# Separate padding rows for the two halves of an expert tile in the scatter-add, and 512-column chunks for splitting the expert weights

A Trainium2 kernel in raw Bass, reviewed for correctness before it was run.

## The reference

~~~python
import numpy as np
import jax
import jax.numpy as jnp
def _softmax(x, axis=-1):
    return jax.nn.softmax(x, axis=axis)
def _gelu(x):
    return jax.nn.gelu(x, approximate=True)
def _silu(x):
    return jax.nn.silu(x)
def _sigmoid(x):
    return jax.nn.sigmoid(x)
def _layernorm(x, axis=-1, eps=1e-05):
    m = jnp.mean(x, axis=axis, keepdims=True)
    v = jnp.var(x, axis=axis, keepdims=True)
    return (x - m) / jnp.sqrt(v + eps)
def _scatter_add(tgt, idx, src, axis=0):
    return tgt.at[idx].add(src)
def _segment_sum(src, seg, n):
    return jax.ops.segment_sum(src, seg, n)
kernel_name = 'mk_gps_d1_gnn_r16_7db51c'
def setup_inputs(seed: int=0):
    np.random.seed(seed)
    _w = jnp.asarray
    def _rec_inputs():
        import jax
        import jax.numpy as jnp
        _gk = jax.random.key(seed)
        x = -0.0002117 + 1 * jax.random.normal(jax.random.fold_in(_gk, 1), (6250, 256), jnp.float32)
        src = jax.random.randint(jax.random.fold_in(_gk, 2), (100000,), 0, 6250, jnp.int32)
        dst = jnp.minimum((6250 * jax.random.uniform(jax.random.fold_in(_gk, 3), (100000,)) ** 2.0).astype(jnp.int32), 99999)
        _o = jnp.argsort(dst, stable=True)
        src = src[_o]
        dst = dst[_o]
        edge_weight = jax.random.uniform(jax.random.fold_in(_gk, 12), (100000,), jnp.float32, 0.0, 1)
        return (x, src, dst, edge_weight)
    x, src, dst, edge_weight = _rec_inputs()
    def _L0_gnn_setup():
        import jax, jax.numpy as jnp
        import numpy as np
        N_NODES = 6250
        N_EDGES = 100000
        IN_F = 256
        HID = 256
        OUT_F = 256
        BN_EPS = 1e-05
        def make_quaternion_mul(kernel):
            dim = kernel.shape[1] // 4
            r, i, j, k = jnp.split(kernel, 4, axis=1)
            r2 = jnp.concatenate([r, -i, -j, -k], axis=0)
            i2 = jnp.concatenate([i, r, -k, j], axis=0)
            j2 = jnp.concatenate([j, k, r, -i], axis=0)
            k2 = jnp.concatenate([k, -j, i, r], axis=0)
            return jnp.concatenate([r2, i2, j2, k2], axis=1)
        key = jax.random.key(seed)
        ks = jax.random.split(key, 6)
        x = jax.random.normal(ks[0], (N_NODES, IN_F), dtype=jnp.float32)
        rows = jax.random.randint(ks[1], (N_EDGES,), 0, N_NODES, dtype=jnp.int32)
        cols = jax.random.randint(ks[2], (N_EDGES,), 0, N_NODES, dtype=jnp.int32)
        edge_vals = jax.random.uniform(ks[3], (N_EDGES,), dtype=jnp.float32)
        stdv1 = np.sqrt(6.0 / (IN_F // 4 + HID))
        weight1 = jax.random.uniform(ks[4], (IN_F // 4, HID), dtype=jnp.float32, minval=-stdv1, maxval=stdv1)
        stdv2 = np.sqrt(6.0 / (HID // 4 + OUT_F))
        weight2 = jax.random.uniform(ks[5], (HID // 4, OUT_F), dtype=jnp.float32, minval=-stdv2, maxval=stdv2)
        gamma = jnp.ones((HID,), dtype=jnp.float32)
        beta = jnp.zeros((HID,), dtype=jnp.float32)
        return {'x': x, 'rows': rows, 'cols': cols, 'edge_vals': edge_vals, 'weight1': weight1, 'weight2': weight2, 'gamma': gamma, 'beta': beta}
    _L0_gnn_all = _L0_gnn_setup()
    _L0_gnn_in = {k: v for k, v in _L0_gnn_all.items() if k in ('weight1', 'weight2', 'gamma', 'beta')}
    del _L0_gnn_all
    def _L0_mix_setup():
        import jax, jax.numpy as jnp
        import numpy as np
        MIDC = 256
        HEADS = 8
        HEADC = MIDC // HEADS
        EPS = 1e-05
        def _ln(x, gamma, beta):
            mu = jnp.mean(x, axis=-1, keepdims=True)
            var = jnp.var(x, axis=-1, keepdims=True)
            return (x - mu) * jax.lax.rsqrt(var + EPS) * gamma + beta
        key = jax.random.key(seed)
        ks = jax.random.split(key, 8)
        B, HW, C = (8, 256, MIDC)
        s = 1.0 / np.sqrt(C)
        return {'x': jax.random.normal(ks[0], (B, HW, C), jnp.float32), 'w_qkv': jax.random.normal(ks[1], (C, 3 * C), jnp.float32) * s, 'b_qkv': jnp.zeros((3 * C,), jnp.float32), 'kln_g': jnp.ones((HEADC,), jnp.float32), 'kln_b': jnp.zeros((HEADC,), jnp.float32), 'vln_g': jnp.ones((HEADC,), jnp.float32), 'vln_b': jnp.zeros((HEADC,), jnp.float32), 'w1': jax.random.normal(ks[2], (C, C), jnp.float32) * s, 'b1': jnp.zeros((C,), jnp.float32), 'w2': jax.random.normal(ks[3], (C, C), jnp.float32) * s, 'b2': jnp.zeros((C,), jnp.float32)}
    _L0_mix_all = _L0_mix_setup()
    _L0_mix_in = {k: v for k, v in _L0_mix_all.items() if k in ('w_qkv', 'b_qkv', 'kln_g', 'kln_b', 'vln_g', 'vln_b', 'w1', 'b1', 'w2', 'b2')}
    del _L0_mix_all
    def _L0_ffn_setup():
        import jax, jax.numpy as jnp
        import numpy as np
        TOP_K = 2
        LN_EPS = 1e-05
        key = jax.random.key(seed)
        ks = jax.random.split(key, 8)
        B, S, D, E, H = (16, 1024, 256, 8, 1024)
        x = jax.random.normal(ks[0], (B, S, D), dtype=jnp.float32)
        Wr = jax.random.normal(ks[1], (D, E), dtype=jnp.float32) * 0.1
        br = jnp.zeros((E,), dtype=jnp.float32)
        ln_g = jnp.ones((E, D), dtype=jnp.float32)
        ln_b = jnp.zeros((E, D), dtype=jnp.float32)
        W1 = jax.random.normal(ks[2], (E, D, H), dtype=jnp.float32) * (1.0 / np.sqrt(D))
        b1 = jnp.zeros((E, H), dtype=jnp.float32)
        W2 = jax.random.normal(ks[3], (E, H, D), dtype=jnp.float32) * (1.0 / np.sqrt(H))
        b2 = jnp.zeros((E, D), dtype=jnp.float32)
        return {'x': x, 'Wr': Wr, 'br': br, 'ln_g': ln_g, 'ln_b': ln_b, 'W1': W1, 'b1': b1, 'W2': W2, 'b2': b2}
    _L0_ffn_all = _L0_ffn_setup()
    _L0_ffn_in = {k: v for k, v in _L0_ffn_all.items() if k in ('Wr', 'br', 'ln_g', 'ln_b', 'W1', 'b1', 'W2', 'b2')}
    del _L0_ffn_all
    return {'x': x, 'src': src, 'dst': dst, 'edge_weight': edge_weight, 'L0_gnn_weight1': _L0_gnn_in['weight1'], 'L0_gnn_weight2': _L0_gnn_in['weight2'], 'L0_gnn_gamma': _L0_gnn_in['gamma'], 'L0_gnn_beta': _L0_gnn_in['beta'], 'L0_mix_w_qkv': _L0_mix_in['w_qkv'], 'L0_mix_b_qkv': _L0_mix_in['b_qkv'], 'L0_mix_kln_g': _L0_mix_in['kln_g'], 'L0_mix_kln_b': _L0_mix_in['kln_b'], 'L0_mix_vln_g': _L0_mix_in['vln_g'], 'L0_mix_vln_b': _L0_mix_in['vln_b'], 'L0_mix_w1': _L0_mix_in['w1'], 'L0_mix_b1': _L0_mix_in['b1'], 'L0_mix_w2': _L0_mix_in['w2'], 'L0_mix_b2': _L0_mix_in['b2'], 'L0_ffn_Wr': _L0_ffn_in['Wr'], 'L0_ffn_br': _L0_ffn_in['br'], 'L0_ffn_ln_g': _L0_ffn_in['ln_g'], 'L0_ffn_ln_b': _L0_ffn_in['ln_b'], 'L0_ffn_W1': _L0_ffn_in['W1'], 'L0_ffn_b1': _L0_ffn_in['b1'], 'L0_ffn_W2': _L0_ffn_in['W2'], 'L0_ffn_b2': _L0_ffn_in['b2']}
def reference(x, src, dst, edge_weight, L0_gnn_weight1, L0_gnn_weight2, L0_gnn_gamma, L0_gnn_beta, L0_mix_w_qkv, L0_mix_b_qkv, L0_mix_kln_g, L0_mix_kln_b, L0_mix_vln_g, L0_mix_vln_b, L0_mix_w1, L0_mix_b1, L0_mix_w2, L0_mix_b2, L0_ffn_Wr, L0_ffn_br, L0_ffn_ln_g, L0_ffn_ln_b, L0_ffn_W1, L0_ffn_b1, L0_ffn_W2, L0_ffn_b2):
    import jax
    import jax.numpy as jnp
    def _L0_gnn_ref(x, rows, cols, edge_vals, weight1, weight2, gamma, beta):
        import jax, jax.numpy as jnp
        import numpy as np
        N_NODES = 6250
        N_EDGES = 100000
        IN_F = 256
        HID = 256
        OUT_F = 256
        BN_EPS = 1e-05
        def make_quaternion_mul(kernel):
            dim = kernel.shape[1] // 4
            r, i, j, k = jnp.split(kernel, 4, axis=1)
            r2 = jnp.concatenate([r, -i, -j, -k], axis=0)
            i2 = jnp.concatenate([i, r, -k, j], axis=0)
            j2 = jnp.concatenate([j, k, r, -i], axis=0)
            k2 = jnp.concatenate([k, -j, i, r], axis=0)
            return jnp.concatenate([r2, i2, j2, k2], axis=1)
        hamilton1 = make_quaternion_mul(weight1)
        hamilton2 = make_quaternion_mul(weight2)
        gathered = edge_vals[:, None] * x[cols]
        new_x = jax.ops.segment_sum(gathered, rows, num_segments=N_NODES)
        out1 = new_x @ hamilton1
        mean = jnp.mean(out1, axis=0)
        var = jnp.mean(jnp.square(out1 - mean), axis=0)
        out1 = (out1 - mean) * jax.lax.rsqrt(var + BN_EPS) * gamma + beta
        out1 = jnp.tanh(out1)
        return out1 @ hamilton2
    def _L0_mix_ref(x, w_qkv, b_qkv, kln_g, kln_b, vln_g, vln_b, w1, b1, w2, b2):
        import jax, jax.numpy as jnp
        import numpy as np
        MIDC = 256
        HEADS = 8
        HEADC = MIDC // HEADS
        EPS = 1e-05
        def _ln(x, gamma, beta):
            mu = jnp.mean(x, axis=-1, keepdims=True)
            var = jnp.var(x, axis=-1, keepdims=True)
            return (x - mu) * jax.lax.rsqrt(var + EPS) * gamma + beta
        B, HW, C = x.shape
        bias = x
        qkv = (x @ w_qkv + b_qkv).reshape(B, HW, HEADS, 3 * HEADC)
        qkv = qkv.transpose(0, 2, 1, 3)
        q, k, v = jnp.split(qkv, 3, axis=-1)
        k = _ln(k, kln_g, kln_b)
        v = _ln(v, vln_g, vln_b)
        kv = jnp.einsum('bhnd,bhne->bhde', k, v) / HW
        out = jnp.einsum('bhnd,bhde->bhne', q, kv)
        out = out.transpose(0, 2, 1, 3).reshape(B, HW, C)
        ret = out + bias
        h = jax.nn.gelu(ret @ w1 + b1, approximate=False)
        return h @ w2 + b2 + bias
    def _L0_ffn_ref(x, Wr, br, ln_g, ln_b, W1, b1, W2, b2):
        import jax, jax.numpy as jnp
        import numpy as np
        TOP_K = 2
        LN_EPS = 1e-05
        B, S, D = x.shape
        N = B * S
        xt = x.reshape(N, D)
        logits = xt @ Wr + br
        probs = jax.nn.softmax(logits, axis=-1)
        top_p, top_idx = jax.lax.top_k(probs, TOP_K)
        weights = top_p / top_p.sum(axis=-1, keepdims=True)
        mu = xt.mean(axis=-1, keepdims=True)
        var = ((xt - mu) ** 2).mean(axis=-1, keepdims=True)
        xn = (xt - mu) * jax.lax.rsqrt(var + LN_EPS)
        xe = xn[None, :, :] * ln_g[:, None, :] + ln_b[:, None, :]
        h = jax.nn.gelu(jnp.einsum('end,edh->enh', xe, W1) + b1[:, None, :], approximate=False)
        y = jnp.einsum('enh,ehd->end', h, W2) + b2[:, None, :]
        y_tok = jnp.transpose(y, (1, 0, 2))
        sel = jnp.take_along_axis(y_tok, top_idx[:, :, None], axis=1)
        out = (weights[:, :, None] * sel).sum(axis=1)
        return out.reshape(B, S, D)
    xn = _layernorm(x, axis=-1)
    x = x + _L0_gnn_ref(xn, src, dst, edge_weight, L0_gnn_weight1, L0_gnn_weight2, L0_gnn_gamma, L0_gnn_beta) + _L0_mix_ref(xn[None], L0_mix_w_qkv, L0_mix_b_qkv, L0_mix_kln_g, L0_mix_kln_b, L0_mix_vln_g, L0_mix_vln_b, L0_mix_w1, L0_mix_b1, L0_mix_w2, L0_mix_b2)[0]
    x = x + _L0_ffn_ref(_layernorm(x, axis=-1)[None], L0_ffn_Wr, L0_ffn_br, L0_ffn_ln_g, L0_ffn_ln_b, L0_ffn_W1, L0_ffn_b1, L0_ffn_W2, L0_ffn_b2)[0]
    return x
_drawn_inputs = setup_inputs
def setup_inputs(seed=0):
    import zlib
    import numpy as np
    out = dict(_drawn_inputs(seed))
    spreads = {'L0_gnn_gamma': (1.0, 0.2),
     'L0_gnn_beta': (0.0, 0.1),
     'L0_mix_b_qkv': (0.0, 0.1),
     'L0_mix_kln_g': (1.0, 0.2),
     'L0_mix_kln_b': (0.0, 0.306),
     'L0_mix_vln_g': (1.0, 0.2),
     'L0_mix_vln_b': (0.0, 0.282),
     'L0_mix_b1': (0.0, 0.1),
     'L0_mix_b2': (0.0, 0.1),
     'L0_ffn_br': (0.0, 0.1),
     'L0_ffn_ln_g': (1.0, 0.2),
     'L0_ffn_ln_b': (0.0, 0.348),
     'L0_ffn_b1': (0.0, 0.341),
     'L0_ffn_b2': (0.0, 0.1)}
    factors = {}
    for name, (base, spread) in spreads.items():
        noise = np.random.default_rng([zlib.crc32(name.encode()), seed]).standard_normal(out[name].shape)
        drawn = base * np.exp(spread * noise) if base else spread * noise
        out[name] = jnp.asarray(drawn.astype(out[name].dtype))
    for name, factor in factors.items():
        out[name] = (out[name] * factor).astype(out[name].dtype)
    return out
~~~

## The kernel before

This version failed with a data race:

~~~text
RaceCondition: Single-core race (core 0)
READ(sum_dram) without proper synchronization with prior op WRITE(sum_dram) that updates s_add to 336, but this READ only waited on s_add >= 320. Both are SDMA packets (numbered per (queue, engine) ring, over the whole run, in the order their producers registered them): prior is packet #828 on SWDGE queue 0 (qPoolDynamic) engine 2; current is packet #829 on SWDGE queue 0 (qPoolDynamic) engine 2: same ring (engine 2), but no packet from #828 up to (not including) #829 carries DMB, and a bit on the later packet itself orders nothing before it. Remedy: DMB on the earlier packet (or one between th [cut]
Prior Instruction I-51916 :  PL DMACopy out=[dt.float32@sum_dram_set:[[256, 6400], [1, 256]]] in=[dt.float32@node_set+3900:[[12544, 128], [1, 256]], dt.int32@small_set+510:[[714, 128], [1, 1]], R[Pool_last_index_51914]] queue=qPoolDynamic mode=Copy oob_is_err=True cce_op=AluOpType.add single_packet=False ant_dge_precooked=False  update:S[s_add]+=16
Current Instruction I-51920 :  PL DMACopy out=[dt.float32@sum_dram_set:[[256, 6400], [1, 256]]] in=[dt.float32@node_set+4156:[[12544, 128], [1, 256]], dt.int32@small_set+511:[[714, 128], [1, 1]], R[Pool_last_index_51918]] queue=qPoolDynamic mode=Copy oob_is_err=True cce_op=AluOpType.add single_packet=False ant_dge_precooked=False  update:S[s_add]+=16
~~~

Parts that the change does not touch are left out, as marked.

~~~python
from contextlib import ExitStack
import concourse.bass as bass
from concourse import mybir
P = 128
ALU = mybir.AluOpType
ACT = mybir.ActivationFunctionType
F32 = mybir.dt.float32
F32R = mybir.dt.float32r
BF16 = mybir.dt.bfloat16
I32 = mybir.dt.int32
U32 = mybir.dt.uint32
AX = mybir.AxisListType
EPS = 1e-5
N_ACC = 4
QUAD = 4
MIX_FIRST = 10
MIX_KV = 1.8
MIX_DENSE = 1.05
EARLY = 12
S_QUADS = 3
SLOTS = 256
class Steps:
# ... lines 23 to 29 left out
def gps_layer(nc, x, src, dst, ew, w_gnn1, w_gnn2, w_qkv, row_bkv, kv_ln, w_mix1, w_mix2, cols_mix,
              row_b2, w_router, row_br, w_up, w_down, cols_expert, row_be, out):
    N, D = x.shape
    E = src.shape[0]
    NX, _, H = w_up.shape
    NT = -(-N // P)
    NP_ = NT * P
    TAIL = N - (NT - 1) * P
    ET = -(-E // P)
    EG = -(-ET // P)
    E_TAIL = E - (ET - 1) * P
    KC = D // P
    HC = H // P
    HD = D // 8
    CH = 512
    NCH = -(-NP_ // CH)
    TRASH = NP_
    ACC_ROWS = NP_ + P
    MT = (NP_ * 2 + NX * (SLOTS - 1)) // SLOTS
    LISTS = MT * SLOTS // P
    DX = D + 4
    CT = 7
    G = NT // CT
    NQ = -(-ET // QUAD)
    Q4 = D // 4
    assert ACC_ROWS * D // P // 512 % 5 == 0
    assert ET % 2 == 0 and NT % CT == 0 and D == 2 * P and TRASH % 64 == 0 and LISTS <= P
    xn_dram = nc.dram_tensor("xn_dram", (NP_, D), F32, kind="Internal").ap()
    acc_dram = [nc.dram_tensor(f"acc{i}_dram", (ACC_ROWS, D), F32, kind="Internal").ap() for i in range(N_ACC)]
    xh_dram = nc.dram_tensor("xh_dram", (ACC_ROWS, DX), F32, kind="Internal").ap()
    sum_dram = nc.dram_tensor("sum_dram", (ACC_ROWS, D), F32, kind="Internal").ap()
    with ExitStack() as ctx:
        late = ctx.enter_context(ExitStack())
        def sem(name):
            return ctx.enter_context(nc.semaphore("s_" + name))
        def region(name, words, stack=ctx):
            t = stack.enter_context(nc.sbuf_tensor(name, [P, words], F32))
            at = [0]
            def carve(*shape, dtype=F32):
                n = 1
                for s in shape:
                    n *= s
                ap = t[:, at[0]:at[0] + n]
                at[0] += n
                assert at[0] <= words, (name, at[0], words)
                if dtype != F32:
                    ap = ap.bitcast(dtype)
                if len(shape) == 2:
                    ap = ap.rearrange("p (a b) -> p a b", a=shape[0])
                if len(shape) == 3:
                    ap = ap.rearrange("p (a b c) -> p a b c", a=shape[0], b=shape[1])
                return ap
            def again():
                at[0] = 0
            carve.again = again
            return carve
        bank = [ctx.enter_context(nc.psum_tensor(f"bank{i}", [P, 512], F32)) for i in range(8)]
# ... lines 87 to 100 left out
        ones = ctx.enter_context(nc.sbuf_tensor("ones", [P, P], F32))
        node = region("node", NT * D)
        X = node(NT, D)
# ... lines 104 to 124 left out
        S = third(S_QUADS * QUAD, P)
        OH = third(2 * QUAD, P)
        B = third(2 * QUAD, P)
        M = third(2 * QUAD, D)
# ... lines 129 to 144 left out
        KV = work(KC, P)
# ... lines 146 to 193 left out
        EDGES, WEIGHTS = 16 * 12, 16 * 7
# ... lines 195 to 208 left out
        KV_STEPS = 1 + 4 * NT + 2 + 1
# ... lines 210 to 234 left out
        USES = 3 * KC + 4
# ... lines 236 to 241 left out
        NEGATED = [(i, a, b) for i in range(2) for a in range(4) for b in range(4) if quat[a][b][1] < 0]
# ... lines 243 to 245 left out
        QE = QUAD * P
        q_full = E // QE
        def mix_tensor(e):
# ... lines 249 to 261 left out
            for t in range(NT):
# ... lines 263 to 266 left out
                if t == 0:
                    e.wait_ge(s_bias, 2)
                e.matmul(bank[5][:, :], ones_b, bkv_b, start=False, stop=True).then_inc(s_kvp, 1)
                yield
                yield
# ... lines 272 to 276 left out
            for g in range(2):
                e.wait_ge(s_svd, g + 1)
                if g == 0:
                    e.wait_ge(s_kvcp, NT)
                e.matmul(bank[5][:, g * P:(g + 1) * P], ones[:, :], kvd[:, 0:P], start=True, stop=True).then_inc(s_svp, 1)
                yield
            e.wait_ge(s_kvready, 1)
            for c in range(NCH):
# ... lines 285 to 295 left out
                for m in range(KC):
                    if n >= 3:
                        e.wait_ge(*mix_uses[n - 3])
                    e.wait_ge(s_mqa, KC * c + m + 1)
                    e.matmul(mix_bank(n)[:, 0:w], KV[:, m, :], qT[:, m, 0:w], start=True, stop=True).then_inc(s_mo, 1)
                    n += 1
                    yield
# ... lines 303 to 311 left out
                for j in range(w // P):
                    e.wait_ge(*mix_uses[n - 3])
                    e.wait_ge(s_mha, KC * c + KC)
                    for q in range(KC):
                        e.matmul(mix_bank(n)[:, 0:D], hT_mix[:, q, j * P:(j + 1) * P], Wm2[:, q, :], start=(q == 0), stop=False)
                    e.matmul(mix_bank(n)[:, 0:D], ones_b, b2_b, start=False, stop=True).then_inc(s_mfp, 1)
                    n += 1
                    if j % 2:
                        yield
        def tensor_edges(e):
# ... lines 322 to 329 left out
            e.wait_ge(s_diag, 2)
            e.matmul(bank[2][:, 0:2 * P], ones[:, :], diag.rearrange("p a b -> p (a b)"), start=True, stop=True).then_inc(s_diagp, 1)
            e.wait_ge(s_split, 1)
            for use in range(6):
# ... lines 334 to 341 left out
            e.wait_ge(s_miss, 1)
            e.matmul(bank[2][:, 0:1], ones[:, :], missed, start=True, stop=True).then_inc(s_missp, 1)
            def spread(q):
                if q >= 2:
# ... lines 346 to 387 left out
        def mix_vector(e):
            e.wait_ge(s_w, WEIGHTS)
            ring_waits(e)
            for row, row_b in ((bkv, bkv_b), (b2row, b2_b)):
# ... lines 392 to 403 left out
                e.scalar_tensor_tensor(out=row_b, in0=r, scalar=ident[:, 2:3], in1=row_b, op0=ALU.mult, op1=ALU.add).then_inc(s_bias, 1)
                e.wait_ge(s_bias, 1 if row is bkv else 2)
            yield
            d3 = kvd.rearrange("p (g d) -> p g d", d=HD)
# ... lines 408 to 439 left out
            for g in range(2):
                sums = kvar[:, 2 * g:2 * g + 2]
                R, T = kvs[:, g, 0:P], kvs[:, g, P:2 * P]
                vec.wait()
                vec.done(e.tensor_copy(sums, bank[6 + g][:, P:P + 2]))
                vec.wait()
                e.tensor_scalar(kvd[:, 0:P], ident, sums[:, 1:2], None, ALU.mult).then_inc(s_svd, 1)
                e.wait_ge(s_svp, g + 1)
                vec.done(e.tensor_tensor(heads4(R), heads4(bank[5][:, g * P:(g + 1) * P]), gv, ALU.mult))
# ... lines 449 to 487 left out
        def vector_edges(e):
            e.memset(ones[:, :], 1.0).then_inc(s_ones, 1)
            e.memset(zeros, 0.0).then_inc(s_zeros, 1)
            e.wait_ge(s_masks, 1)
            e.tensor_copy(ident_b, ident).then_inc(s_identb, 1)
# ... lines 493 to 495 left out
            for ap, v in ((raw_src, NP_ - 1), (raw_dst, N - 1), (raw_w, 0.0)):
                e.memset(ap[:, full, :], v).then_inc(s_epad, 1)
            e.memset(raw_dstq[:, 1, :], N - 1).then_inc(s_epad, 1)
            e.memset(bkv, 0.0).then_inc(s_wz, 1)
            e.memset(b2row, 0.0).then_inc(s_wz, 1)
            for c in range(G):
# ... lines 502 to 508 left out
                vec.wait()
                e.tensor_scalar(ve[:, a:b], mv[:, a:b, 1], EPS, None, ALU.add).then_inc(s_ve, 1)
                e.wait_ge(s_root, c + 1)
                e.reciprocal(rstd[:, a:b], ve[:, a:b]).then_inc(s_rstd, 1)
# ... lines 513 to 537 left out
            for h in range(2):
                e.tensor_scalar(diag[:, h, :], ident, least[:, h:h + 1], None, ALU.mult).then_inc(s_diag, 1)
            e.wait_ge(s_diagp, 1)
            e.tensor_copy(base_row, bank[2][:, 0:2 * P]).then_inc(s_base, 1)
# ... lines 542 to 563 left out
            def select(q):
# ... lines 565 to 569 left out
                e.tensor_tensor(S[:, at:at + n, :], bank[q % 2][:, 0:n * P].rearrange("p (a b) -> p a b", a=n),
                                src_c[:, lo:lo + n].unsqueeze(2).broadcast_to((P, n, P)), ALU.is_equal).then_inc(s_select, 1)
                if q >= 2:
                    e.wait_ge(s_bt, q - 1)
# ... lines 574 to 647 left out
        def scalar_edges(e):
            e.wait_ge(s_epad, 3)
            for ap, dram in ((raw_src, src), (raw_dst, dst), (raw_w, ew)):
                e.dma_start(ap[:, 0:full, :], dram[0:e_full].rearrange("(g t j) -> t g j", t=P, j=P)).then_inc(s_edges, 16)
                e.dma_start(ap[0:last_rows, full, :],
                            dram[e_full:e_full + last_rows * P].rearrange("(t j) -> t j", j=P)).then_inc(s_edges, 16)
# ... lines 654 to 701 left out
            for _ in mixer:
                pass
        def iota_mask(e, ap, op, step):
            return e.affine_select(out=ap, in_=ones[:, :], compare_op=op, fill=0.0, base=0,
                                   pattern=[[step, P]], channel_multiplier=-step)
        def gpsimd_edges(e):
            e.wait_ge(s_ones, 1)
            iota_mask(e, ident, ALU.is_equal, -1).then_inc(s_masks, 1)
            iota_mask(e, before, ALU.is_gt, 1).then_inc(s_masks, 1)
            iota_mask(e, after_, ALU.is_gt, -1).then_inc(s_masks, 1)
            e.iota(trash_col, [[0, 1]], base=TRASH, channel_multiplier=1,
                   allow_small_or_imprecise_dtypes=True).then_inc(s_masks, 1)
            e.iota(iota8, [[1, 8]], base=0, channel_multiplier=0, allow_small_or_imprecise_dtypes=True).then_inc(s_masks, 1)
            e.iota(iota_p, [[1, P]], base=0, channel_multiplier=0, allow_small_or_imprecise_dtypes=True).then_inc(s_masks, 1)
            for c in range(G):
                a, b = c * CT, (c + 1) * CT
                e.wait_ge(s_xn, b)
                e.tensor_tensor(X[:, a:b, :], X[:, a:b, :], xn_ring[:, c % 2], ALU.add).then_inc(s_xplus, 1)
            for q in range(NQ):
                e.wait_ge(s_idx, q + 1)
                for t in tiles(q):
# ... lines 723 to 728 left out
                    e.indirect_dma_start(acc_dram[i], bass.IndirectOffsetOnAxis(put_i[:, t:t + 1], 0), M[:, t % (2 * QUAD), :],
                                         None, compute_op=ALU.add).then_inc(s_put[i], 16)
        def sync_edges(e):
            xt = x[0:(NT - 1) * P, :].rearrange("(t p) d -> p t d", p=P)
# ... lines 733 to 737 left out
            PIECE = ACC_ROWS * D // P // 512 // 5
            def fill(n):
                i, j = n // 5, n % 5
                rows = acc_dram[i].rearrange("(p r) d -> p (r d)", p=P).rearrange("p (a b) -> p a b", b=512)
                e.dma_start(rows[:, j * PIECE:(j + 1) * PIECE, :],
                            zeros.unsqueeze(1).broadcast_to((P, PIECE, 512))).then_inc(s_acc0[i], 16)
            e.wait_ge(s_zeros, 1)
            for c in range(G):
# ... lines 746 to 789 left out
        with nc.Block() as block:
            @block.tensor
            def _(e):
                with if_missed(e):
                    def sum_missed(t):
# ... lines 795 to 798 left out
                        e.matmul(bank[3 + t % 2][:, 0:D], OH[:, t % 2, :], win[:, t % 3, :],
                                 start=True, stop=True).then_inc(second_sum, 1)
                    for t in range(ET):
                        if t >= 2:
# ... lines 803 to 811 left out
            def _(e):
                with if_missed(e):
                    e.tensor_scalar(far, dst_rel, float(P), None, ALU.is_ge).then_inc(second_table, 1)
                    e.wait_ge(second_table, 1)
                    e.scalar_tensor_tensor(out=far, in0=dst_rel, scalar=0.0, in1=far,
# ... lines 817 to 827 left out
                    for t in range(ET):
# ... lines 829 to 831 left out
                        e.tensor_scalar(OH[:, t % 2, :], bank[t % 2][:, 0:P], src_c[:, t:t + 1], missing[:, t:t + 1],
                                        ALU.is_equal, ALU.mult).then_inc(second_select, 1)
            @block.scalar
            def _(e):
# ... lines 836 to 843 left out
            def _(e):
                with if_missed(e):
                    def put_missed(t):
# ... lines 847 to 849 left out
                        e.indirect_dma_start(acc_dram[t % N_ACC], bass.IndirectOffsetOnAxis(put_i[:, t:t + 1], 0),
                                             M[:, QUAD + t % 2, :], None, compute_op=ALU.add).then_inc(added[t % N_ACC], 16)
                    e.wait_ge(second_table, 5)
                    for t in range(ET):
# ... lines 854 to 884 left out
        L = work(NT, NX)
# ... lines 886 to 905 left out
        tot = work(NX)
        toti = work(NX, dtype=I32)
        endf = work(NX)
        base = work(NX)
        tile_start = work(MT)
        tcmp = work(MT, NX)
        hot_lo = work(4, 2 * P // 2).bitcast(BF16).rearrange("p s (i n) -> p s i n", i=2)
        hot = work(4, 2 * LISTS // 2).bitcast(BF16).rearrange("p s (i n) -> p s i n", i=2)
        hot_hi = work(4, 4 * LISTS // 2).bitcast(BF16).rearrange("p s (i v n) -> p s i v n", i=2, v=2)
        iota_b = work(P // 2).bitcast(BF16)
        slot_f = work(LISTS)
        slot_t = work(LISTS)
        s_accl = [sem(f"accl{i}") for i in range(3)]
        s_accs, s_accp, s_newT, s_o1p, s_o1 = sem("accs"), sem("accp"), sem("newT"), sem("o1p"), sem("o1")
        s_bst, s_bnv, s_bnr, s_bn, s_tanh = sem("bst"), sem("bnv"), sem("bnr"), sem("bn"), sem("tanh")
        s_tok, s_brz, s_rw, s_xtra = sem("tok"), sem("brz"), sem("rw"), sem("xtra")
        s_o2p, s_x2, s_ve2, s_root2 = sem("o2p"), sem("xsum"), sem("ve2"), sem("root2")
        s_z, s_zp, s_zT, s_lg = sem("z"), sem("zp"), sem("zT"), sem("lg")
        s_L, s_sm, s_idf, s_exp = sem("L"), sem("sm"), sem("idf"), sem("exp")
        s_wgt, s_xh = sem("wgt"), sem("xh")
        s_sumd = sem("sumd")
        s_xhd = [sem(f"xhd{i}") for i in range(3)]
        s_flat, s_rank, s_tst, s_tex = sem("flat"), sem("rank"), sem("tst"), sem("tex")
        s_hot, s_hota, s_list = sem("hot"), sem("hota"), sem("list")
        s_slot = sem("slot")
        pairs = -(-NT // 2)
        def in_pair(u):
            return range(2 * u, min(2 * u + 2, NT))
        products = [[u // 2 - 1] if u % 2 == 0 and u else [] for u in range(pairs)]
        measures = [[u // 2 - 1] if u % 2 and u > 1 else [] for u in range(pairs)]
        def group(g):
            return range(g * CT, (g + 1) * CT)
        roots = [(1, 0), (1, 1)]
        for g in range(G):
            roots += [(2, g)] + ([(1, g + 2)] if g + 2 < G else [])
        def nth_root(norm, g):
            return roots.index((norm, g)) + 1
# ... lines 943 to 945 left out
        def tensor_nodes(e):
# ... lines 947 to 985 left out
            def logit(t):
# ... lines 987 to 991 left out
                for q in range(KC):
                    e.matmul(pl, zT[:, t % 2, q, :], Wr[:, q, :], start=(q == 0), stop=False)
                e.matmul(pl, ones[:, :], brow, start=False, stop=True).then_inc(s_lg, 1)
            for t in range(2 * CT):
                second_product(t)
# ... lines 997 to 1007 left out
            e.matmul(bank[0][:, 0:NT * NX], ones[:, :], flat, start=True, stop=True)
            e.matmul(bank[1][:, 0:NT * NX], before, flat, start=True, stop=True).then_inc(s_rank, 1)
            e.wait_ge(s_zT, NT)
            for t in range(NT):
# ... lines 1012 to 1018 left out
        def vector_nodes(e):
# ... lines 1020 to 1040 left out
            vec.wait()
            e.tensor_scalar(bsc, bmv[:, :, 1], EPS, None, ALU.add).then_inc(s_bnv, 1)
            e.wait_ge(s_bnr, 1)
            vec.done(e.reciprocal(bsc, bsc))
# ... lines 1045 to 1064 left out
            def norm_variance(a, b):
                vec.wait()
                e.tensor_scalar(ve[:, a:b], mv[:, a:b, 1], EPS, None, ALU.add).then_inc(s_ve2, 1)
            def norm_inverse(norm, g):
                a, b = g * CT, (g + 1) * CT
# ... lines 1070 to 1171 left out
            vec.wait()
            e.wait_ge(s_tst, 1)
            vec.done(e.tensor_tensor(tcmp, tile_start.unsqueeze(2).broadcast_to((P, MT, NX)),
                                     endf.unsqueeze(1).broadcast_to((P, MT, NX)), ALU.is_ge))
# ... lines 1176 to 1194 left out
            vec.wait()
            vec.done(e.tensor_scalar(pos_b, pos_i, 7, None, ALU.logical_shift_right))
            vec.wait()
            vec.done(e.tensor_copy(pos_hi, pos_b))
            vec.wait()
            vec.done(e.tensor_scalar(pos_b, pos_i, P - 1, None, ALU.bitwise_and))
            vec.wait()
            vec.done(e.tensor_copy(pos_lo, pos_b))
            vec.wait()
            for t in range(NT):
                s = t % 4
                if t >= 4:
                    e.wait_ge(s_list, t - 3)
                e.tensor_tensor(hot[:, s], iota_b[:, 0:LISTS].unsqueeze(1).broadcast_to((P, 2, LISTS)),
                                pos_hi[:, t, :].unsqueeze(2).broadcast_to((P, 2, LISTS)), ALU.is_equal).then_inc(s_hot, 1)
                e.tensor_tensor(hot_lo[:, s], iota_b.unsqueeze(1).broadcast_to((P, 2, P)),
                                pos_lo[:, t, :].unsqueeze(2).broadcast_to((P, 2, P)), ALU.is_equal).then_inc(s_hot, 1)
            e.wait_ge(s_list, NT)
            vec.done(e.tensor_scalar(slot_f, bank[7][:, 0:LISTS], 64.0, float(TRASH), ALU.mult, ALU.add))
            vec.wait()
            vec.done(e.tensor_tensor(slot_f, slot_f, bank[7][:, LISTS:2 * LISTS], ALU.add))
            vec.wait()
            vec.done(e.tensor_scalar(slot_t, slot_f, float(TRASH), trash_col, ALU.is_equal, ALU.mult))
            vec.wait()
            e.tensor_tensor(slot_i, slot_f, slot_t, ALU.max).then_inc(s_slot, 1)
        def scalar_nodes(e):
            def first_evict(c):
                lo, hi, w = chunk(c)
                for m in range(KC):
                    e.wait_ge(s_o1p, KC * c + m + 1)
                    e.activation(out1T[:, m, lo:hi], bank[4 + (2 * c + m) % 4][:, 0:w], ACT.Copy).then_inc(s_o1, 1)
            evicted = 0
            for u in range(pairs):
                for t in in_pair(u):
                    e.wait_ge(s_accp, t + 1)
                    e.activation(newT[:, :, t * P:(t + 1) * P], bank[t % 4][:, 0:2 * P].rearrange("p (k n) -> p k n", k=KC),
                                 ACT.Copy).then_inc(s_newT, 1)
                for c in products[u]:
                    first_evict(c)
                    evicted += 1
            for c in range(evicted, NCH):
                first_evict(c)
            e.wait_ge(s_bnv, 1)
            e.activation(bsc, bsc, ACT.Sqrt).then_inc(s_bnr, 1)
            e.dma_start(xh_dram[TRASH:TRASH + P, :], zeros[:, 0:DX]).then_inc(s_xtra, 16)
            e.dma_start(sum_dram[TRASH:TRASH + P, :], zeros[:, 0:D]).then_inc(s_xtra, 16)
            e.wait_ge(s_bn, 1)
            for c in range(NCH):
                lo, hi, w = chunk(c)
                for m in range(KC):
                    k = e.activation(out1T[:, m, lo:hi], out1T[:, m, lo:hi], ACT.Tanh, bias=bbi[:, m:m + 1], scale=bsc[:, m:m + 1])
                k.then_inc(s_tanh, 1)
            def norm_root(norm, g):
                a, b = g * CT, (g + 1) * CT
                e.wait_ge(s_ve2, nth_root(norm, g))
                e.activation(ve[:, a:b], ve[:, a:b], ACT.Sqrt).then_inc(s_root2, 1)
            norm_root(1, 0)
            norm_root(1, 1)
# ... lines 1253 to 1266 left out
            for t in range(NT):
                s = t % 4
                e.wait_ge(s_hot, 2 * t + 1)
                if t >= 4:
                    e.wait_ge(s_list, t - 3)
                for v, part in enumerate((token_hi, token_lo)):
                    k = e.activation(hot_hi[:, s, :, v, :], hot[:, s], ACT.Copy, scale=part[:, t:t + 1])
                k.then_inc(s_hota, 1)
        def gpsimd_nodes(e):
            e.wait_ge(s_bn, 1)
            e.iota(token, [[P, NT]], base=0, channel_multiplier=1).then_inc(s_tok, 1)
            e.iota(tile_start, [[SLOTS, MT]], base=0, channel_multiplier=0,
                   allow_small_or_imprecise_dtypes=True).then_inc(s_tst, 1)
        def sync_nodes(e):
            e.wait_ge(s_mfin, NT)
            e.wait_ge(s_mh, KC * NCH)
            e.wait_ge(s_mfp, NT)
            e.wait_ge(s_mha, KC * NCH)
            e.wait_ge(s_ham, 1)
            for u in range(pairs):
                n = len(in_pair(u))
                if u >= 3:
                    e.wait_ge(s_accp, in_pair(u - 3)[-1] + 1)
                for i in range(N_ACC):
                    e.dma_start(accs[:, u % 3, i, 0:n * D].rearrange("p (t d) -> p t d", d=D),
# ... lines 1292 to 1295 left out
            def summed(g):
                e.wait_ge(s_x2, CT * (g + 1))
                e.dma_start(sum_dram[g * CT * P:(g + 1) * CT * P, :].rearrange("(t p) d -> p t d", p=P),
                            X[:, g * CT:(g + 1) * CT, :]).then_inc(s_sumd, 16)
            def normed(g):
# ... lines 1301 to 1319 left out
        up = ctx.enter_context(nc.sbuf_tensor("up_parts", [P, 4 * KC * H + 2 * 2 * KC * SLOTS], F32R))
        down = ctx.enter_context(nc.sbuf_tensor("down_parts", [P, 4 * HC * D + 2 * HC * SLOTS], F32R))
        def parts(tensor, at, n, a, b):
            return tensor[:, at:at + n * a * b].rearrange("p (n a b) -> p n a b", n=n, a=a)
        W1s = parts(up, 0, 4, KC, H)
        xTs = parts(up, 4 * KC * H, 4, KC, SLOTS)
        W2s = parts(down, 0, 4, HC, D)
        hTs = parts(down, 4 * HC * D, 2, HC, SLOTS)
        node.again()
        xe = node(3, 2, DX)
        ecol = node(3, 2 * KC + HC)
        erow = node(3, D)
        xf = node(KC, SLOTS)
        hf = node(2, 2 * SLOTS)
        yb = node(2, 2, D)
        wsel = node(2, 4)
        s_w1 = [sem(f"w1{i}") for i in range(2)]
        s_w2 = [sem(f"w2{i}") for i in range(2)]
        s_ec = [sem(f"ec{i}") for i in range(3)]
        s_xe = [sem(f"xe{i}") for i in range(3)]
        s_w1h, s_w2h, s_w1l, s_w2l = sem("w1h"), sem("w2h"), sem("w1l"), sem("w2l")
        s_xeT, s_xf, s_xl, s_wr, s_ws = sem("xeT"), sem("xf"), sem("xl"), sem("wr"), sem("ws")
        s_l1, s_g, s_hh, s_hl, s_l2 = sem("l1"), sem("g"), sem("hh"), sem("hl"), sem("l2")
        s_y, s_add, s_out = sem("y"), sem("add"), sem("out")
        TERMS = ((0, 0), (0, 1), (1, 0))
        WIDE = 1024
        WIDES = KC * H // WIDE
        def flat_part(Ws, i, half, j):
            w = Ws[:, 2 * (i % 2) + half].rearrange("p a b -> p (a b)")
            return w[:, j * WIDE:(j + 1) * WIDE]
        def flat_raw(W, i, j):
            return W[:, i % 2].rearrange("p a b -> p (a b)")[:, j * WIDE:(j + 1) * WIDE]
        def tensor_experts(e):
            def rows_in(i):
                e.wait_ge(s_xe[i % 3], 32 * (i // 3 + 1))
                if i:
                    e.wait_ge(s_xf, i)
                for q in range(KC):
                    for c in range(2):
                        k = e.transpose(bank[0][:, q * SLOTS + c * P:q * SLOTS + (c + 1) * P], xe[:, i % 3, c, q * P:(q + 1) * P], ident)
                k.then_inc(s_xeT, 1)
            e.wait_ge(s_slot, 1)
            rows_in(0)
            for i in range(MT):
                b = i % 2
                e.wait_ge(s_xl, i + 1)
                e.wait_ge(s_w1l, WIDES * (i + 1))
                for h in range(HC):
                    if i and h % 2 == 0:
                        e.wait_ge(s_g, HC * (i - 1) + h + 2)
                    ps = bank[1 + (h // 2) % 4][:, (h % 2) * SLOTS:(h % 2 + 1) * SLOTS]
                    for q in range(KC):
                        for wp, xp in TERMS:
                            k = e.matmul(ps, W1s[:, 2 * b + wp, q, h * P:(h + 1) * P], xTs[:, 2 * b + xp, q, :],
                                         start=(q == 0 and (wp, xp) == TERMS[0]), stop=(q == KC - 1 and (wp, xp) == TERMS[-1]))
                    k.then_inc(s_l1, 1)
                if i + 1 < MT:
                    rows_in(i + 1)
                e.wait_ge(s_w2l, WIDES * (i + 1))
                if i:
                    e.wait_ge(s_y, 2 * i)
                for h in range(HC):
                    if h % 2 == 0:
                        e.wait_ge(s_hl, 4 * i + h // 2 + 1)
                    for c in range(2):
                        for hp, wp in TERMS:
                            k = e.matmul(bank[5 + c][:, 0:D], hTs[:, hp, h, c * P:(c + 1) * P], W2s[:, 2 * b + wp, h, :],
                                         start=(h == 0 and hp == 0 and wp == 0), stop=(h == HC - 1 and hp == 1))
                k.then_inc(s_l2, 1)
        def vector_experts(e):
            def low(i, W, Ws, high, done, j):
                e.wait_ge(high, WIDES * (i + 1))
                e.tensor_tensor(flat_part(Ws, i, 1, j), flat_raw(W, i, j), flat_part(Ws, i, 0, j).bitcast(F32),
                                ALU.subtract).then_inc(done, 1)
            def rows_in(i):
                b = i % 2
                e.wait_ge(s_xf, i + 1)
                if i >= 2:
                    e.wait_ge(s_l1, HC * (i - 1))
                vec.done(e.tensor_copy(xTs[:, 2 * b], xf))
                vec.wait()
                e.tensor_tensor(xTs[:, 2 * b + 1], xf, xTs[:, 2 * b].bitcast(F32), ALU.subtract).then_inc(s_xl, 1)
                ws = wsel[:, b, :].rearrange("p (c n) -> p c n", n=2)
                e.wait_ge(s_xe[i % 3], 32 * (i // 3 + 1))
                if i >= 2:
                    e.wait_ge(s_y, 2 * (i - 1))
                e.tensor_scalar(ws, xe[:, i % 3, :, D + 2:D + 4], tex[:, i:i + 1], None, ALU.is_equal).then_inc(s_wr, 1)
                e.wait_ge(s_wr, 2 * i + 1)
                e.tensor_tensor(ws, ws, xe[:, i % 3, :, D:D + 2], ALU.mult).then_inc(s_wr, 1)
                e.wait_ge(s_wr, 2 * i + 2)
                e.tensor_tensor(wsel[:, b, 0:4:2], wsel[:, b, 0:4:2], wsel[:, b, 1:4:2], ALU.add).then_inc(s_ws, 1)
            e.wait_ge(s_o2p, NT)
            e.wait_ge(s_slot, 1)
            landed_rows(e)
            e.wait_ge(s_exp, G)
            for j in range(WIDES):
                low(0, W1, W1s, s_w1h, s_w1l, j)
            rows_in(0)
            for j in range(WIDES):
                low(0, W2, W2s, s_w2h, s_w2l, j)
            for i in range(MT):
                b = i % 2
                for j in range(4):
                    two = hTs[:, :, 2 * j:2 * j + 2, :].rearrange("p n a b -> p n (a b)")
                    e.wait_ge(s_hh, 4 * i + j + 1)
                    if i:
                        e.wait_ge(s_l2, i)
                    e.tensor_tensor(two[:, 1], hf[:, j % 2, :], two[:, 0].bitcast(F32), ALU.subtract).then_inc(s_hl, 1)
                    if i + 1 < MT and j % 2:
                        low(i + 1, W1, W1s, s_w1h, s_w1l, j // 2)
                if i + 1 < MT:
                    rows_in(i + 1)
                    for j in range(WIDES):
                        low(i + 1, W2, W2s, s_w2h, s_w2l, j)
                for c in range(2):
                    e.wait_ge(s_l2, i + 1)
                    e.wait_ge(s_ec[i % 3], 32 * (i // 3 + 1))
                    if i >= 2:
                        e.wait_ge(s_add, 16 * (2 * i - 4 + c + 1))
                    vec.done(e.tensor_tensor(yb[:, b, c, :], bank[5 + c][:, 0:D], erow[:, i % 3, :], ALU.add))
                    vec.wait()
                    e.wait_ge(s_ws, i + 1)
                    e.tensor_scalar(yb[:, b, c, :], yb[:, b, c, :], wsel[:, b, 2 * c:2 * c + 1], None, ALU.mult).then_inc(s_y, 1)
        def scalar_experts(e):
            def high(i, W, Ws, loaded, done):
                e.wait_ge(loaded[i % 2], 16 * (i // 2 + 1))
                for j in range(WIDES):
                    k = e.activation(flat_part(Ws, i, 0, j), flat_raw(W, i, j), ACT.Copy)
                    k.then_inc(done, 1)
            def rows_in(i):
                e.wait_ge(s_xeT, i + 1)
                e.wait_ge(s_ec[i % 3], 32 * (i // 3 + 1))
                if i:
                    e.wait_ge(s_xl, i)
                for q in range(KC):
                    k = e.activation(xf[:, q, :], bank[0][:, q * SLOTS:(q + 1) * SLOTS], ACT.Identity,
                                     bias=ecol[:, i % 3, KC + q:KC + q + 1], scale=ecol[:, i % 3, q:q + 1])
                k.then_inc(s_xf, 1)
            e.wait_ge(s_o2p, NT)
            high(0, W1, W1s, s_w1, s_w1h)
            rows_in(0)
            e.wait_ge(s_slot, 1)
            landed_rows(e)
            high(0, W2, W2s, s_w2, s_w2h)
            high(1, W1, W1s, s_w1, s_w1h)
            for i in range(MT):
                for j in range(4):
                    e.wait_ge(s_l1, HC * i + 2 * j + 2)
# ... lines 1468 to 1476 left out
                    e.activation(hTs[:, 0, 2 * j:2 * j + 2, :].rearrange("p a b -> p (a b)"), hf[:, j % 2, :],
                                 ACT.Copy).then_inc(s_hh, 1)
                if i + 1 < MT:
                    rows_in(i + 1)
                    high(i + 1, W2, W2s, s_w2, s_w2h)
                if i + 2 < MT:
                    e.wait_ge(s_l1, HC * (i + 1))
                    high(i + 2, W1, W1s, s_w1, s_w1h)
        def gpsimd_experts(e):
            def gather(i):
                if i >= 3:
                    e.wait_ge(s_xeT, i - 2)
                    e.wait_ge(s_wr, 2 * (i - 2))
                for c in range(2):
                    e.indirect_dma_start(xe[:, i % 3, c, :], None, xh_dram,
                                         bass.IndirectOffsetOnAxis(slot_i[:, 2 * i + c:2 * i + c + 1], 0)).then_inc(s_xe[i % 3], 16)
            e.wait_ge(s_slot, 1)
            e.wait_ge(s_xtra, 32)
            landed_rows(e)
            e.wait_ge(s_sumd, 16 * G)
            e.wait_ge(s_z, NT)
            for i in range(3):
                gather(i)
            for i in range(MT):
                if 3 <= i + 2 < MT:
                    gather(i + 2)
                for c in range(2):
                    n = 2 * i + c
                    e.wait_ge(s_y, n + 1)
                    if i and c == 0:
                        e.wait_ge(s_add, 16 * 2 * i)
                    e.indirect_dma_start(sum_dram, bass.IndirectOffsetOnAxis(slot_i[:, n:n + 1], 0), yb[:, i % 2, c, :], None,
                                         compute_op=ALU.add).then_inc(s_add, 16)
        def sync_experts(e):
            def load(i):
                b = i % 2
                if i >= 2:
                    e.wait_ge(s_w1l, WIDES * (i - 1))
                    e.wait_ge(s_w2l, WIDES * (i - 1))
                if i >= 3:
                    e.wait_ge(s_y, 2 * (i - 2))
                x_ = e.value_load(tex_i[0:1, i:i + 1], min_val=0, max_val=NX - 1)
                e.dma_start(W1[:, b], w_up[bass.ds(x_, 1), :, :].rearrange("a (k p) n -> p (a k) n", p=P)).then_inc(s_w1[b], 16)
                e.dma_start(ecol[:, i % 3, :], cols_expert[bass.ds(x_, 1), :, :].rearrange("a p n -> (a p) n")).then_inc(s_ec[i % 3], 16)
                e.dma_start(erow[:, i % 3, :], row_be[bass.ds(x_, 1), :].broadcast_to((P, D))).then_inc(s_ec[i % 3], 16)
                e.dma_start(W2[:, b], w_down[bass.ds(x_, 1), :, :].rearrange("a (k p) n -> p (a k) n", p=P)).then_inc(s_w2[b], 16)
            e.wait_ge(s_tex, 1)
            e.wait_ge(s_sumd, 16 * G)
            e.wait_ge(s_z, NT)
            landed_rows(e)
            for i in range(MT):
                load(i)
            e.wait_ge(s_add, 16 * 2 * MT)
            copy_out(e, (0, 2))
            e.wait_ge(s_out, 16 * 4)
        def copy_out(e, pieces):
            step = N * D // 4
            for i in pieces:
                o_, s_ = (a.rearrange("n d -> (n d)")[i * step:(i + 1) * step].rearrange("(a b) -> a b", a=80) for a in (out, sum_dram))
                e.dma_start(o_, s_).then_inc(s_out, 16)
        tensor_experts(nc.tensor)
# ... lines 1538 to 1540 left out
        sync_experts(nc.sync)
        nc.scalar.wait_ge(s_add, 16 * 2 * MT)
        copy_out(nc.scalar, (1, 3))
        nc.scalar.wait_ge(s_out, 16 * 4)
def kernel(x, src, dst, edge_weight, L0_gnn_weight1, L0_gnn_weight2, L0_gnn_gamma, L0_gnn_beta, L0_mix_w_qkv,
# ... lines 1546 to 1555 left out
    NX = L0_ffn_W1.shape[0]
# ... lines 1557 to 1570 left out
    args = [nc.dram_tensor(n, a.shape, mybir.dt.from_np(a.dtype), kind="ExternalInput").ap() for n, a in arrays.items()]
    out = nc.dram_tensor("out", tuple(x.shape), F32, kind="ExternalOutput").ap()
# ... lines 1573 to 1576 left out
~~~

## The change

Each expert tile scatter-adds its 256 slots as two indirect DMAs that run without a wait between them. The change gives empty slots of even and odd list columns their own 128 padding rows, so that the two DMAs of one tile never name the same row of `sum_dram`. A GpSimd iota builds the table `slot_pad` of padding rows, `xh_dram` and `sum_dram` grow to `TRASH + 2 * P` rows, and both padding blocks are zeroed. The high/low split of the expert weights goes back to four chunks of `CH` = 512 columns, with the `low` chunks of the next tile's W1 interleaved one per step with the hidden-layer subtractions.

~~~diff
--- before.py
+++ after.py
@@ -55,10 +55,10 @@
     assert ACC_ROWS * D // P // 512 % 5 == 0
     assert ET % 2 == 0 and NT % CT == 0 and D == 2 * P and TRASH % 64 == 0 and LISTS <= P
     xn_dram = nc.dram_tensor("xn_dram", (NP_, D), F32, kind="Internal").ap()
     acc_dram = [nc.dram_tensor(f"acc{i}_dram", (ACC_ROWS, D), F32, kind="Internal").ap() for i in range(N_ACC)]
-    xh_dram = nc.dram_tensor("xh_dram", (ACC_ROWS, DX), F32, kind="Internal").ap()
-    sum_dram = nc.dram_tensor("sum_dram", (ACC_ROWS, D), F32, kind="Internal").ap()
+    xh_dram = nc.dram_tensor("xh_dram", (TRASH + 2 * P, DX), F32, kind="Internal").ap()
+    sum_dram = nc.dram_tensor("sum_dram", (TRASH + 2 * P, D), F32, kind="Internal").ap()
     with ExitStack() as ctx:
         late = ctx.enter_context(ExitStack())
         def sem(name):
             return ctx.enter_context(nc.semaphore("s_" + name))
@@ -914,8 +914,9 @@
         hot_hi = work(4, 4 * LISTS // 2).bitcast(BF16).rearrange("p s (i v n) -> p s i v n", i=2, v=2)
         iota_b = work(P // 2).bitcast(BF16)
         slot_f = work(LISTS)
         slot_t = work(LISTS)
+        slot_pad = work(LISTS // 2, 2)
         s_accl = [sem(f"accl{i}") for i in range(3)]
         s_accs, s_accp, s_newT, s_o1p, s_o1 = sem("accs"), sem("accp"), sem("newT"), sem("o1p"), sem("o1")
         s_bst, s_bnv, s_bnr, s_bn, s_tanh = sem("bst"), sem("bnv"), sem("bnr"), sem("bn"), sem("tanh")
         s_tok, s_brz, s_rw, s_xtra = sem("tok"), sem("brz"), sem("rw"), sem("xtra")
@@ -1213,9 +1214,11 @@
             vec.done(e.tensor_scalar(slot_f, bank[7][:, 0:LISTS], 64.0, float(TRASH), ALU.mult, ALU.add))
             vec.wait()
             vec.done(e.tensor_tensor(slot_f, slot_f, bank[7][:, LISTS:2 * LISTS], ALU.add))
             vec.wait()
-            vec.done(e.tensor_scalar(slot_t, slot_f, float(TRASH), trash_col, ALU.is_equal, ALU.mult))
+            e.wait_ge(s_tst, 2)
+            vec.done(e.scalar_tensor_tensor(out=slot_t, in0=slot_f, scalar=float(TRASH), in1=slot_pad.rearrange("p a b -> p (a b)"),
+                                            op0=ALU.is_equal, op1=ALU.mult))
             vec.wait()
             e.tensor_tensor(slot_i, slot_f, slot_t, ALU.max).then_inc(s_slot, 1)
         def scalar_nodes(e):
             def first_evict(c):
@@ -1235,10 +1238,12 @@
             for c in range(evicted, NCH):
                 first_evict(c)
             e.wait_ge(s_bnv, 1)
             e.activation(bsc, bsc, ACT.Sqrt).then_inc(s_bnr, 1)
-            e.dma_start(xh_dram[TRASH:TRASH + P, :], zeros[:, 0:DX]).then_inc(s_xtra, 16)
-            e.dma_start(sum_dram[TRASH:TRASH + P, :], zeros[:, 0:D]).then_inc(s_xtra, 16)
+            for half in range(2):
+                rows = slice(TRASH + half * P, TRASH + (half + 1) * P)
+                e.dma_start(xh_dram[rows, :], zeros[:, 0:DX]).then_inc(s_xtra, 16)
+                e.dma_start(sum_dram[rows, :], zeros[:, 0:D]).then_inc(s_xtra, 16)
             e.wait_ge(s_bn, 1)
             for c in range(NCH):
                 lo, hi, w = chunk(c)
                 for m in range(KC):
@@ -1275,8 +1280,10 @@
         def gpsimd_nodes(e):
             e.wait_ge(s_bn, 1)
             e.iota(token, [[P, NT]], base=0, channel_multiplier=1).then_inc(s_tok, 1)
             e.iota(tile_start, [[SLOTS, MT]], base=0, channel_multiplier=0,
+                   allow_small_or_imprecise_dtypes=True).then_inc(s_tst, 1)
+            e.iota(slot_pad, [[0, LISTS // 2], [P, 2]], base=TRASH, channel_multiplier=1,
                    allow_small_or_imprecise_dtypes=True).then_inc(s_tst, 1)
         def sync_nodes(e):
             e.wait_ge(s_mfin, NT)
             e.wait_ge(s_mh, KC * NCH)
@@ -1341,15 +1348,13 @@
         s_xeT, s_xf, s_xl, s_wr, s_ws = sem("xeT"), sem("xf"), sem("xl"), sem("wr"), sem("ws")
         s_l1, s_g, s_hh, s_hl, s_l2 = sem("l1"), sem("g"), sem("hh"), sem("hl"), sem("l2")
         s_y, s_add, s_out = sem("y"), sem("add"), sem("out")
         TERMS = ((0, 0), (0, 1), (1, 0))
-        WIDE = 1024
-        WIDES = KC * H // WIDE
-        def flat_part(Ws, i, half, j):
+        def flat_part(Ws, i, half, j=None):
             w = Ws[:, 2 * (i % 2) + half].rearrange("p a b -> p (a b)")
-            return w[:, j * WIDE:(j + 1) * WIDE]
+            return w if j is None else w[:, j * CH:(j + 1) * CH]
         def flat_raw(W, i, j):
-            return W[:, i % 2].rearrange("p a b -> p (a b)")[:, j * WIDE:(j + 1) * WIDE]
+            return W[:, i % 2].rearrange("p a b -> p (a b)")[:, j * CH:(j + 1) * CH]
         def tensor_experts(e):
             def rows_in(i):
                 e.wait_ge(s_xe[i % 3], 32 * (i // 3 + 1))
                 if i:
@@ -1362,9 +1367,9 @@
             rows_in(0)
             for i in range(MT):
                 b = i % 2
                 e.wait_ge(s_xl, i + 1)
-                e.wait_ge(s_w1l, WIDES * (i + 1))
+                e.wait_ge(s_w1l, 4 * (i + 1))
                 for h in range(HC):
                     if i and h % 2 == 0:
                         e.wait_ge(s_g, HC * (i - 1) + h + 2)
                     ps = bank[1 + (h // 2) % 4][:, (h % 2) * SLOTS:(h % 2 + 1) * SLOTS]
@@ -1374,9 +1379,9 @@
                                          start=(q == 0 and (wp, xp) == TERMS[0]), stop=(q == KC - 1 and (wp, xp) == TERMS[-1]))
                     k.then_inc(s_l1, 1)
                 if i + 1 < MT:
                     rows_in(i + 1)
-                e.wait_ge(s_w2l, WIDES * (i + 1))
+                e.wait_ge(s_w2l, 4 * (i + 1))
                 if i:
                     e.wait_ge(s_y, 2 * i)
                 for h in range(HC):
                     if h % 2 == 0:
@@ -1387,9 +1392,9 @@
                                          start=(h == 0 and hp == 0 and wp == 0), stop=(h == HC - 1 and hp == 1))
                 k.then_inc(s_l2, 1)
         def vector_experts(e):
             def low(i, W, Ws, high, done, j):
-                e.wait_ge(high, WIDES * (i + 1))
+                e.wait_ge(high, 4 * (i + 1))
                 e.tensor_tensor(flat_part(Ws, i, 1, j), flat_raw(W, i, j), flat_part(Ws, i, 0, j).bitcast(F32),
                                 ALU.subtract).then_inc(done, 1)
             def rows_in(i):
                 b = i % 2
@@ -1411,12 +1416,12 @@
             e.wait_ge(s_o2p, NT)
             e.wait_ge(s_slot, 1)
             landed_rows(e)
             e.wait_ge(s_exp, G)
-            for j in range(WIDES):
+            for j in range(4):
                 low(0, W1, W1s, s_w1h, s_w1l, j)
             rows_in(0)
-            for j in range(WIDES):
+            for j in range(4):
                 low(0, W2, W2s, s_w2h, s_w2l, j)
             for i in range(MT):
                 b = i % 2
                 for j in range(4):
@@ -1424,13 +1429,13 @@
                     e.wait_ge(s_hh, 4 * i + j + 1)
                     if i:
                         e.wait_ge(s_l2, i)
                     e.tensor_tensor(two[:, 1], hf[:, j % 2, :], two[:, 0].bitcast(F32), ALU.subtract).then_inc(s_hl, 1)
-                    if i + 1 < MT and j % 2:
-                        low(i + 1, W1, W1s, s_w1h, s_w1l, j // 2)
+                    if i + 1 < MT:
+                        low(i + 1, W1, W1s, s_w1h, s_w1l, j)
                 if i + 1 < MT:
                     rows_in(i + 1)
-                    for j in range(WIDES):
+                    for j in range(4):
                         low(i + 1, W2, W2s, s_w2h, s_w2l, j)
                 for c in range(2):
                     e.wait_ge(s_l2, i + 1)
                     e.wait_ge(s_ec[i % 3], 32 * (i // 3 + 1))
@@ -1442,9 +1447,9 @@
                     e.tensor_scalar(yb[:, b, c, :], yb[:, b, c, :], wsel[:, b, 2 * c:2 * c + 1], None, ALU.mult).then_inc(s_y, 1)
         def scalar_experts(e):
             def high(i, W, Ws, loaded, done):
                 e.wait_ge(loaded[i % 2], 16 * (i // 2 + 1))
-                for j in range(WIDES):
+                for j in range(4):
                     k = e.activation(flat_part(Ws, i, 0, j), flat_raw(W, i, j), ACT.Copy)
                     k.then_inc(done, 1)
             def rows_in(i):
                 e.wait_ge(s_xeT, i + 1)
@@ -1490,9 +1495,9 @@
                 for c in range(2):
                     e.indirect_dma_start(xe[:, i % 3, c, :], None, xh_dram,
                                          bass.IndirectOffsetOnAxis(slot_i[:, 2 * i + c:2 * i + c + 1], 0)).then_inc(s_xe[i % 3], 16)
             e.wait_ge(s_slot, 1)
-            e.wait_ge(s_xtra, 32)
+            e.wait_ge(s_xtra, 64)
             landed_rows(e)
             e.wait_ge(s_sumd, 16 * G)
             e.wait_ge(s_z, NT)
             for i in range(3):
@@ -1510,10 +1515,10 @@
         def sync_experts(e):
             def load(i):
                 b = i % 2
                 if i >= 2:
-                    e.wait_ge(s_w1l, WIDES * (i - 1))
-                    e.wait_ge(s_w2l, WIDES * (i - 1))
+                    e.wait_ge(s_w1l, 4 * (i - 1))
+                    e.wait_ge(s_w2l, 4 * (i - 1))
                 if i >= 3:
                     e.wait_ge(s_y, 2 * (i - 2))
                 x_ = e.value_load(tex_i[0:1, i:i + 1], min_val=0, max_val=NX - 1)
                 e.dma_start(W1[:, b], w_up[bass.ds(x_, 1), :, :].rearrange("a (k p) n -> p (a k) n", p=P)).then_inc(s_w1[b], 16)
~~~

## The check

The check is the build for the chip, then a run in the instruction-level simulator with its race detector on. The run must end, and the outputs must be finite and agree with the reference within bounds. The ways it can end:

A. it passes
B. a data race: two accesses to the same memory (SBUF, PSUM or DRAM) that nothing orders, a PSUM bank conflict among them
C. a semaphore race: a wait that different increments can meet, or an increment or clear that is not ordered with a wait and can change what the wait sees
D. deadlock or hang: instructions wait on each other for ever, whether the build finds the cycle, the simulator stops, or the run times out
E. NaN or inf turns up in an output or on the way
F. wrong values: finite, but they differ from the reference by more than the check allows
G. a read of memory that was never written or still holds another tile's data, or an access out of bounds
H. the build refuses the kernel: no space, an operand or instruction that the hardware rules do not allow, or a check of the builder such as low-precision accumulation
I. the chip stops the program with an error

## The review, before the run

Sizes: NT = 49, NP_ = TRASH = 6272, MT = 14584 // 256 = 56, LISTS = 112, KC·H = HC·D = 2048.

**The reported race.** The two instructions are tile 10, c = 0 and c = 1: the second waited only for 320 = 16·2·10. With `trash_col`, an empty slot at partition p in either column named row TRASH + p, so a last expert tile with fewer than 128 tokens collided.
- `slot_pad` holds 6272 + p + 128·b at flat column 2a + b, and `slot_i` is read at column `2 * i + c`. The two halves therefore use rows 6272–6399 and 6400–6527.
- Real tokens do not collide, because a tile belongs to one expert and a token appears once per expert.
- Inside one DMA the rows differ by partition.
- Across tiles, `e.wait_ge(s_add, 16 * 2 * i)` at c = 0 waits for every earlier add. Wholly empty tiles are covered too.

**Bounds and initialisation.** The highest row is 6527 and both DRAM tensors have 6528 rows. The `half` loop zeroes both blocks in both tensors: four DMAs, 64 counts. `e.wait_ge(s_xtra, 64)` stands before the first gather and add. Padding rows carry weight 0, so they add a finite zero. `copy_out` reads only the first N rows.

**`slot_pad`.** GpSimd writes it once, after `s_bn`, and Vector reads it after `e.wait_ge(s_tst, 2)`. The earlier `e.wait_ge(s_tst, 1)` needs only `tile_start`, the first of two increments by the same engine. `s_masks` is already used with partial waits in this way. The `scalar_tensor_tensor` computes (slot_f == 6272)·slot_pad and the `max` selects it. All values are exact in fp32, and real tokens stay below 6272.

**Chunk counts.** Four chunks of 512 make 2048 for both weight tensors.
- `high` increments inside its loop, 4 per tile, and `low` waits for 4·(i + 1).
- `low` for W1 now runs at every j, giving 4 per tile. W2 also gives 4.
- Tensor waits for 4·(i + 1). `load(i)` waits for 4·(i − 1), which is the end of tile i − 2, the last user of that raw buffer.

**Reuse of W1s.** `low(i + 1, W1, …, 0)` now runs at j = 0. It follows `s_hh` ≥ 4i + 1, which needs tile i's first matmuls. Tensor runs in order, so tile i − 1's reads of that half are over.

**Deadlock.** The new j = 0 wait needs `high(i + 1, W1)`, which Scalar issues before its trip i (before the loop for tile 1). That needs `load(i + 1)`, hence `low(i − 1, W2)` and the `s_y` of tile i − 2. Vector has finished both by then, so there is no cycle.

**yb reuse.** Vector waits for `16 * (2 * i - 4 + c + 1)` while two adds may share `s_add`. The Trainium skill's page on DMA warns that increments of two transfers in flight can fill such a count. This wait is unchanged, and the previous run got through several tiles with it before stopping elsewhere. It is fragile on the chip, but the detector evidently counts cumulative targets.

**Least trust.** `slot_pad = work(LISTS // 2, 2)` adds 112 words at the end of `work`, whose size is in a part left out; the assert in `carve` would refuse an overflow. The same words may have held an edge-phase buffer. `s_bn` comes after the accumulator loads, which `sync_nodes` starts only once the mixer counts are complete, so those uses should be ordered. One exception would be `zeros`, if it lay there: its four DMAs are not ordered before the iota. A use of `WIDES` in lines left out would also break the build, but none is likely there.

**Numerics.** The high/low arithmetic is the same in narrower pieces. The previous run never reached the final comparison, so some doubt about values remains.

Chances: A 0.77, B 0.07, C 0.02, D 0.02, E 0.01, F 0.04, G 0.01, H 0.05, I 0.01.

Forecast: A

## The result

The version failed with a semaphore race.

~~~text
SemaphoreRace: DVE (I-49923) waits for semaphore $254 s_add >= 1712, which can be met by Pool (I-53323) (incremented it to 1712) and also by Pool (I-53323) (incremented it to 1712), Pool (I-53327) (incremented it to 1728), Pool (I-53336) (incremented it to 1760): on hardware the wait may pass after either.
~~~

## The repair

A later version passed the same check. Against the failing version:

~~~diff
--- before.py
+++ after.py
@@ -1433,20 +1433,20 @@
                     if i + 1 < MT:
                         low(i + 1, W1, W1s, s_w1h, s_w1l, j)
                 if i + 1 < MT:
                     rows_in(i + 1)
                     for j in range(4):
                         low(i + 1, W2, W2s, s_w2h, s_w2l, j)
                 for c in range(2):
                     e.wait_ge(s_l2, i + 1)
                     e.wait_ge(s_ec[i % 3], 32 * (i // 3 + 1))
-                    if i >= 2:
-                        e.wait_ge(s_add, 16 * (2 * i - 4 + c + 1))
+                    if i >= 2 and c == 0:
+                        e.wait_ge(s_add, 16 * 2 * (i - 1))
                     vec.done(e.tensor_tensor(yb[:, b, c, :], bank[5 + c][:, 0:D], erow[:, i % 3, :], ALU.add))
                     vec.wait()
                     e.wait_ge(s_ws, i + 1)
                     e.tensor_scalar(yb[:, b, c, :], yb[:, b, c, :], wsel[:, b, 2 * c:2 * c + 1], None, ALU.mult).then_inc(s_y, 1)
         def scalar_experts(e):
             def high(i, W, Ws, loaded, done):
                 e.wait_ge(loaded[i % 2], 16 * (i // 2 + 1))
                 for j in range(4):
                     k = e.activation(flat_part(Ws, i, 0, j), flat_raw(W, i, j), ACT.Copy)
~~~

## Why

**The fault.** It is the wait in `vector_experts` before `yb` is overwritten:

`if i >= 2:`
`e.wait_ge(s_add, 16 * (2 * i - 4 + c + 1))`

The value in the message fixes the trip. 1712 is 16·107, so 2·i − 4 + c + 1 = 107 and 2·i + c = 110. With MT = 56 that is i = 55, c = 0, the last trip. Vector is about to write `yb[:, 1, 0, :]`. It needs add n = 106, the first half of tile 53, to have finished with those bytes.

On GpSimd, tile 53's c = 0 add waits for `16 * 2 * i` = 1696. The c = 1 add waits only for `s_y`, not for the first add. Both are then in flight on one semaphore, with targets 1712 and 1728. Each adds its 16 counts piece by piece as the DMA engines finish, so 16 counts above 1696 may be a mixture of the two adds. The threshold 1712 lies in the middle of the pair and names neither add. The message says this with the instructions that reach 1712 and 1728.

The message also lists 1760, which is 16·110, the second add of tile 54. That tile's first add waits for 1728, so its increments come too late to help 1712 be met falsely. Why the tool lists 1760 and leaves out 1744 is not settled.

**Why the last trip.** The same expression falls in the middle of a pair at c = 0 of every trip from 2 on. An inference from the code explains why only trip 55 is reported.
- For i up to 54, Vector runs `rows_in(i + 1)` before the `c` loop. It waits there for both DMAs of gather i + 1.
- From gather 3 on, GpSimd issues gather i + 1 at its trip i − 1, after the adds of tile i − 2.
- The Trainium skill's page on DMA says that a completion increment lands only after all earlier writes of that engine, and that software-generated DMAs post from all 16 engines.
- A full gather count therefore implies that tile i − 2's adds are complete, and the `s_add` wait is already met.
- At i = 55 the test `i + 1 < MT` fails. There is no gather wait, and `s_add` stands alone.

**Where the fault came from.** The change did not write this wait; it is the same in the version before. That run stopped on the DRAM race between the two adds of tile 10 (the first takes `s_add` to 336), before the last trip. The `slot_pad` rows let the run go on, and the old fault showed.

**The repair.** `if i >= 2 and c == 0:` with `16 * 2 * (i - 1)` waits once for the whole pair. At i = 55 that is 16·2·54 = 1728, all the counts of tiles 0 to 53. No other add can help to reach it, since tile 54's first add waits for the same 1728. The threshold is the one that c = 1 used before; it now stands in front of both writes of `yb[:, b]`, so c = 1 needs no wait of its own.

This cures the ambiguity and does not merely silence the check. The repair has no other changed line. The padding rows, `s_xtra` at 64, the iota and the 512-column chunks pass unchanged in the later version.

## On a chip

It could do harm: the wait can pass on a mixture of counts while some engine has not finished with `yb[:, 1, 0, :]`, and tile 55's values could then be added to tile 53's rows. This rests on the Trainium skill's page on DMA, which reports stale data on trn2 when two transfers in flight share one semaphore; that this kernel goes wrong on a chip is not run.

## The review in hindsight

The review found the place and the mechanism and then let both go. The step that went wrong is: "This wait is unchanged, and the previous run got through several tiles with it before stopping elsewhere. It is fragile on the chip, but the detector evidently counts cumulative targets."

It assumed that trips that raised no report vouch for all 56, and that the detector accepts a threshold inside a pair of DMAs in flight. The previous run's report names the 21st and 22nd adds of 112; the 21st takes `s_add` to 336.

The last trip was not worked out. At i = 55 the guard `if i + 1 < MT:` drops `rows_in(i + 1)` and its wait on `s_xe`, which on earlier trips comes after the adds in question. The threshold there is 1712, while GpSimd has two adds running from 1696 to 1728 with no wait on `s_add` between them. The code shows this before any run. The review gave C 0.02 and named the end of `work` as the place of least trust.

Its account of the padding rows, the bounds, the chunk counts and the reuse of `W1s` held: the later version passes with all of that unchanged.

## What to carry to other kernels

When two DMAs in flight add to one semaphore, wait only for a total that includes both, and check that no later DMA can add to it before that total is reached. A run that stopped early says nothing about the trips it never reached. Work out the last trip of a pipelined loop by itself: a guard such as `i + 1 < MT` can remove a wait that had been ordering things by accident. When a repair removes the first reported race, examine again the unchanged waits that the run can now reach.
